# A change to a kernel

A Trainium2 kernel in raw Bass. Each change is traced through the code before it is run; then its result is given, and at the end why.

## The inputs

From the reference program:

~~~python
kernel_name = 'mk_gnn_resnorm_d2_gnn_r8_ab39b9'
~~~

The reference program's inputs, by name, type and shape:

~~~text
x: float32 [1024, 512]
src: int32 [16384]
dst: int32 [16384]
edge_weight: float32 [16384]
L0_gnn_W_gcn: float32 [2, 512, 512]
L0_gnn_b_gcn: float32 [2, 512]
L0_gnn_W_mlp: float32 [2, 512, 512]
L0_gnn_b_mlp: float32 [2, 512]
L1_gnn_W1: float32 [512, 512]
L1_gnn_b1: float32 [512]
L1_gnn_W2: float32 [512, 512]
L1_gnn_b2: float32 [512]
~~~

## The kernel

This version passes the check below. Parts that the changes do not touch are left out, as marked.

~~~python
from contextlib import ExitStack
import concourse.bass as bass
from concourse import mybir
F32 = mybir.dt.float32
F32R = mybir.dt.float32r
BF16 = mybir.dt.bfloat16
I32 = mybir.dt.int32
U8 = mybir.dt.uint8
ALU = mybir.AluOpType
ACT = mybir.ActivationFunctionType
AX = mybir.AxisListType
P = 128
BANK = 512
SLOPE = 0.01
EPS = 1e-5
WINDOW = 12
REGION = 52
PITCH = 64
SLACK = 16
G = 16
R = 2
def gnn_resnorm(nc, x, src, dst, weight, wg, bg, wm, bm, w1, b1, w2, b2, out):
    N, D = x.shape
    E = src.shape[0]
    NB = N // P
    KD = D // P
    CH = E // P
    HALF = NB // 2
    COLS = NB * WINDOW
    NR = -(-(N - WINDOW + 1) // REGION)
    PER = E // N
    assert D == BANK and CH == P and N == 2 * BANK and NB == 8 and KD == 4 and CH * PER == N * PER * CH // N
    STEP = N // CH
    closing = [min(CH - 1, -(-(REGION * (r + 1) + SLACK) // STEP) - 1) for r in range(NR)]
# ... lines 35 to 37 left out
    AHEAD = 5
    LATE_END = NR - 1 - AHEAD
    BOUNDARIES = [(1, 4), (5, 8), (9, 12), (13, 14), (15, 16), (17, 17), (18, 19)]
    assert NR == 20
    BATCHES, b0 = [], 0
# ... lines 43 to 46 left out
    NBATCH = len(BATCHES)
    batch_of = {b: n for n, (b, _) in enumerate(BATCHES)}
    with ExitStack() as ctx:
        start = (nc.sbuf_base + 31) // 32 * 32
        KB = 1024
        ADJ, ATH, B1, B2, WA, WB, SM = (start + k * KB for k in (0, 64, 96, 128, 160, 176, 192))
        SIZES = {F32: 4, F32R: 4, I32: 4, BF16: 2}
        cursor = {}
        def at(name, region, shape, dtype):
            size = SIZES[dtype]
            for n in shape[1:]:
                size *= n
            offset = cursor.get(region, region)
            cursor[region] = offset + (size + 31) // 32 * 32
            return nc.alloc_sbuf_tensor_at(name, shape, dtype, offset=offset)
        def again(region, skip=0):
            cursor[region] = region + skip
        adj = at("adj", ADJ, [P, NB, N], F32)
        cnt = at("cnt", ADJ, [P, NB, N], F32R)
# ... lines 66 to 85 left out
        sel, hot = [], []
        for n, region in enumerate((B1, B1, B2)):
            if n == 2:
                again(B2, 16 * KB)
# ... lines 90 to 109 left out
        again(B2, 16 * KB)
        late_ends = at("late_ends", B2, [P, 2, NB, NR - 1 - LATE_END, WINDOW], F32)
        again(B2)
        bias_rows = at("bias_rows", B2, [3, D], F32)
# ... lines 114 to 138 left out
        bg_raw = at("bg_raw", SM, [P, KD], F32)
        bg_parts = at("bg_parts", SM, [P, KD, 2], F32R)
        flags = at("flags", SM, [1, 8], I32)
        off_row = at("off_row", SM, [1, P], I32)
        none = at("none", SM, [P, P], BF16)
        ones3 = at("ones3", SM, [3, P], F32)
        base_row = at("base_row", SM, [1, P], F32)
        step_row = at("step_row", SM, [1, P], F32)
        cursor[SM] -= 12 * P
        bias_bc = at("bias_bc", SM, [P, D], F32)
        deg_acc = at("deg_acc", SM, [P, NB, REGION], F32)
        LAST = len(BOUNDARIES) - 1
        SUMMED = BOUNDARIES[LAST - 1][1] + 1
        LATE = cursor[SM]
        ramp4 = at("ramp4", SM, [P, 4, P], BF16)
        tables = at("tables", SM, [P, 5, CH, R], BF16)
        src_i = at("src_i", SM, [P, P], I32)
        w_e = at("w_e", SM, [P, P], F32)
        dst_f = at("dst_f", SM, [P, P], F32)
        ramp = at("ramp", SM, [P, P], F32)
        dst_i = at("dst_i", SM, [P, P], I32)
        hi_i = at("hi_i", SM, [P, P], I32)
        lo_i = at("lo_i", SM, [P, P], I32)
        hi_f = at("hi_f", SM, [P, P], F32)
        lo_f = at("lo_f", SM, [P, P], F32)
        rel_f = at("rel_f", SM, [P, P], F32)
        col_f = at("col_f", SM, [P, P], F32)
        w_rest = at("w_rest", SM, [P, P], F32)
        assert cursor[SM] <= nc.sbuf_usable_end, (cursor[SM], nc.sbuf_usable_end)
        cursor[SM] = LATE
        tmp = at("tmp", SM, [P, 3, BANK], F32)
        col_scale = at("col_scale", SM, [P, N], F32)
        assert cursor[SM] <= nc.sbuf_usable_end
        cursor[SM] = LATE
        cnt_sums = at("cnt_sums", SM, [P, N], F32)
        used = [0]
        def columns(n):
            used[0] += n
            assert used[0] <= 200
            return small[:, used[0] - n:used[0]]
        deg, dinv, dis, power = columns(8), columns(8), columns(8), columns(8)
        deg_pos, deg_safe, deg1 = columns(8), columns(8), columns(8)
        deg_most, deg_last = columns(8), columns(8)
        bias_t, b1_t = columns(4), columns(4)
        stats, mean_var, rstd, shift = columns(12), columns(4), columns(4), columns(2)
        pidx, base_low, base_high, base = columns(1), columns(1), columns(1), columns(1)
        over_high, over_low, spill, off, off_sum = columns(1), columns(1), columns(1), columns(1), columns(1)
        ones_col = columns(1)
        bounds, jumps, jumped = columns(NR - 1), columns(NR - 1), columns(NR - 1)
        max_row = small[0:1, 199:200]
        psum = ctx.enter_context(nc.psum_tensor("psum", [P, 8, BANK], F32))
        flat_bytes = psum.rearrange("p b n -> p (b n)").bitcast(U8)
        WIDE = (4, 5, 6, 7)
        ring = []
        fillers = {3: [("wgt0", 0, 0, KD)], 10: [("wgt0", 1, 0, KD), ("wgt0", 2, 0, KD)], 15: [("wgt0", 3, 0, KD)],
                   27: [("wc0", 0, 0, KD)], 31: [("wc0", 1, 0, KD), ("prep", 4, 0, KD)], 34: [("wc0", 2, 0, 2)],
                   40: [("wc0", 2, 2, KD), ("wc0", 3, 0, 2)], 47: [("wc0", 3, 2, KD), ("bias0", 0, 0, KD)],
                   53: [("biasb0", 0, 0, KD), ("wgt1", 0, 0, KD), ("wgt1", 1, 0, KD)],
                   60: [("wgt1", 2, 0, KD), ("wgt1", 3, 0, KD)], 66: [("bias1", 0, 0, KD)],
                   73: [("biasb1", 0, 0, KD), ("wc1", 0, 0, 2)], 79: [("wc1", 0, 2, KD)], 86: [("wc1", 1, 0, 2)],
                   92: [("wc1", 1, 2, KD)], 99: [("wc1", 2, 0, 2)], 105: [("wc1", 2, 2, 3)], 112: [("wc1", 2, 3, KD)],
                   CH - 1: [("wc1", 3, 0, KD)]}
        stops = sorted(set(closing) | set(fillers))
        filling = [(name, i) for c in sorted(fillers) for name, i, k0, k1 in fillers[c] if k1 == KD]
        loads = {15: [16], 31: [32], 47: [48, 64], 73: [80], 86: [96], 105: [112]}
        ring += [("prep", 0, 5), ("prep", 1, 6), ("prep", 2, 7), ("prep", 3, 4)]
        n_fill = [0]
        def in_ring(name, i, banks):
            ring.append((name, i, banks[n_fill[0] % len(banks)]))
            n_fill[0] += 1
        for name, i in filling:
            in_ring(name, i, WIDE)
        for j in range(NB):
            in_ring("at", j, WIDE)
        for name, count in (("at_b", NB), ("dinvb", 2), ("g1_b", KD)):
            for i in range(count):
                in_ring(name, i, WIDE)
        ring += [("g1_a", f, f) for f in range(KD)]
        n_fill[0] = 0
        for name, count in (("deg1", 1), ("h1", 2 * KD), ("y1", NB), ("disb", 2), ("h2", NB), ("g2", 2 * KD),
                            ("h3", 2 * KD), ("y3", NB), ("h4", NB)):
            for i in range(count):
                in_ring(name, i, range(8))
        place = {(name, i): b for name, i, b in ring}
        def bank(name, i=0):
            return psum[:, place[(name, i)], :]
        def sets_made(n):
            return 5 * (n + 1)
        def buffer_of(n):
            return max(0, n - 2) % 3
        def first_of(n):
            return BATCHES[n][0] if n < 3 else 0
        ends_of = [b + n - 1 for b, n in BATCHES]
        def batch_is_used(eng, n):
            if ends_of[n] in closing:
                eng.wait_ge(region_done, closing.index(ends_of[n]) + 1)
            else:
                eng.wait_ge(batch_used, sum(1 for c in ends_of[:n + 1] if c not in closing))
        def copies(r):
            return sum(4 if q % 2 else 2 for q in range(r + 1))
        def ends_at(kind, b0, b1):
            if b0 > LATE_END:
                return late_ends[:, kind, :, b0 - LATE_END - 1:b1 - LATE_END, :]
            return bass.AP(tensor=(cnt if kind else adj), offset=REGION * (b0 + AHEAD) + WINDOW,
                           ap=[[NB * N, P], [N, NB], [REGION, b1 + 1 - b0], [1, WINDOW]])
        sem = lambda name: ctx.enter_context(nc.semaphore(name))
        dst_in, src_in, w_in = sem("dst_in"), sem("src_in"), sem("w_in")
# ... lines 246 to 257 left out
        made, batch_used = sem("made"), sem("batch_used")
        region_done, head_added, evacuated = sem("region_done"), sem("head_added"), sem("evacuated")
        summed, deg_summed, deg_made = sem("summed"), sem("deg_summed"), sem("deg_made")
        adj_ready = sem("adj_ready")
        gen_ready, gen_done, gen_added, gen_step = sem("gen_ready"), sem("gen_done"), sem("gen_added"), sem("gen_step")
        gen_turned = sem("gen_turned")
        deg_ready, pow_ready, dinv_ready = sem("deg_ready"), sem("pow_ready"), sem("dinv_ready")
        wm_high_ready, wm_low_ready = sem("wm_high_ready"), sem("wm_low_ready")
        bg_high, bg_split = sem("bg_high"), sem("bg_split")
# ... lines 267 to 286 left out
        def _(sp):
# ... lines 288 to 292 left out
            sp.dma_start(wm_raw[:], wm[0].rearrange(by_k, p=P)).then_inc(wm_in, 16)
            with nc.allow_non_contiguous_dma(reason="bias columns"):
                sp.dma_start(bg_raw[:], bg[0].rearrange("(k p) -> p k", p=P)).then_inc(bg_in, 16)
                sp.dma_start(b1_t, b1.rearrange("(k p) -> p k", p=P)).then_inc(b1_in, 16)
            sp.dma_start(bias_rows[2:3, :], bm[0:1, :]).then_inc(bm_in, 16)
            sp.wait_ge(done["wgt0"], KD)
# ... lines 299 to 319 left out
        def _(pool):
# ... lines 321 to 324 left out
            pool.iota(base_high, [[0, 1]], base=SLACK, channel_multiplier=STEP, **loose).then_inc(consts, 1)
            pool.iota(bounds, [[REGION, NR - 1]], base=REGION, channel_multiplier=0, **loose).then_inc(consts, 1)
            pool.memset(jumps[:, 0::2], float(2 * BANK - REGION)).then_inc(consts, 1)
            pool.memset(jumps[:, 1::2], float(-2 * BANK - REGION)).then_inc(consts, 1)
            pool.iota(ramp4[:], [[0, 4], [1, P]], base=0, channel_multiplier=0, **loose).then_inc(consts, 1)
            pool.memset(none[:], 0.0).then_inc(consts, 1)
# ... lines 331 to 333 left out
            def split_bg(l):
                pool.wait_ge(bg_in, 16 * (l + 1))
                if l == 1:
                    pool.wait_ge(done["bias0"], 1)
                pool.tensor_copy(bg_parts[:, :, 0], bg_raw[:]).then_inc(bg_high, 1)
                pool.wait_ge(bg_high, l + 1)
                pool.tensor_tensor(bg_parts[:, :, 1], bg_raw[:], bg_parts[:, :, 0].bitcast(F32),
                                   ALU.subtract).then_inc(bg_split, 1)
            def to_power(safe, res, count):
                pool.tensor_tensor(res, safe, power[:, 0:count], ALU.pow).then_inc(pow_ready, 1)
            def sum_regions(n):
                pool.wait_ge(head_added, 2 * n + 1)
                region = lambda r: adj[:, :, REGION * r:REGION * (r + 1)]
                for r in range(BOUNDARIES[n - 1][1] + 1 if n else 1, BOUNDARIES[n][1] + 1):
                    if r > 1:
                        pool.wait_ge(summed, r - 1)
                    pool.tensor_tensor(deg_acc[:], region(0) if r == 1 else deg_acc[:], region(r), ALU.add)\
                        .then_inc(summed, 1)
            split_bg(0)
            sum_regions(0)
            split_bg(1)
            for n in range(1, LAST):
                sum_regions(n)
            pool.wait_ge(deg_ready, 1)
            to_power(deg_safe, dinv, NB)
            def add_loops(counts, read):
                diag = bass.AP(tensor=counts, offset=0, ap=[[NB * N, P], [N + P, NB], [1, P]])
                pool.tensor_tensor(diag, diag.bitcast(F32), ident[:].unsqueeze(1).broadcast_to([P, NB, P]),
                                   ALU.add).then_inc(diag_added, 1)
                pool.wait_ge(diag_added, 1)
                pool.tensor_tensor(cnt_sums[:], read[:, 0, :], read[:, 1, :], ALU.add).then_inc(sums_added, 1)
                for h in range(2, NB):
                    pool.wait_ge(sums_added, h - 1)
                    pool.tensor_tensor(cnt_sums[:], cnt_sums[:], read[:, h, :], ALU.add).then_inc(sums_added, 1)
            pool.wait_ge(adj_ready, 1)
            pool.wait_ge(evacuated, copies(NR - 1))
            pool.wait_ge(x_low_made, NB)
            uncovered = pool.value_load(flags[0:1, 0:1], min_val=0, max_val=1)
            with pool.If(uncovered > 0):
                add_loops(cnt_all, cnt_all[:])
            with pool.Else():
                add_loops(cnt, cnt[:].bitcast(F32))
            pool.wait_ge(taken["deg1"], 1)
            to_power(deg1, dis, NB)
            def to_rstd(b, count):
                pool.wait_ge(var_ready, count)
                r = rstd[:, 2 * (b % 2):2 * (b % 2) + 2]
                pool.tensor_tensor(r[:, 1:2], r[:, 0:1], power[:, 0:1], ALU.pow).then_inc(rstd_ready, 1)
# ... lines 382 to 384 left out
            for b in range(NB):
                pool.wait_ge(x1_low_made, NB)
                pool.tensor_tensor(xs[:, b, :], xs[:, b, :], bias_bc[:], ALU.add).then_inc(rested, 1)
            for b in range(NB):
                to_rstd(b, NB + b + 1)
        @block.scalar
        def _(act):
            def copy(dest, source, **kw):
                return act.activation(dest, source, ACT.Copy, **kw)
            act.wait_ge(prep_done, 1)
            copy(tables[:, 0], bank("prep", 0)[:, 0:P].unsqueeze(2).broadcast_to([P, P, R])).then_inc(low_ready, 1)
            act.wait_ge(prep_done, 2)
            copy(tables[:, 2], bank("prep", 1)[:, 0:P].unsqueeze(2).broadcast_to([P, P, R]))\
                .then_inc(first_term_ready, 1)
            act.wait_ge(prep_done, 4)
            copy(tables[:, 1], bank("prep", 3)[:, 0:P].unsqueeze(2).broadcast_to([P, P, R])).then_inc(column_ready, 1)
            act.wait_ge(rest_ready, 1)
            copy(tables[:, 3], w_rest[:].unsqueeze(2).broadcast_to([P, P, R])).then_inc(second_term_ready, 1)
            def split_wm(l, ks):
                act.wait_ge(wm_next_in if l else wm_in, 16)
                if l == 1:
                    act.wait_ge(done["bias0"], 1)
                for k in ks:
                    copy(wm_high[:, k, :], (wm_next if l else wm_raw)[:, k, :]).then_inc(wm_high_ready, 1)
            def evacuate(r):
                d0 = REGION * r
                slot = psum[:, 2 * (r % 2):2 * (r % 2) + 2, :].rearrange("p k (h d) -> p k h d", d=PITCH)
                act.wait_ge(region_done, r + 1)
                if r % 2 == 0:
                    d1 = min(d0 + PITCH, N)
                else:
                    d1 = min(d0 + REGION, N)
                for n, (b0, b1) in enumerate(BOUNDARIES):
                    if b0 + AHEAD == r:
                        act.wait_ge(head_added, 2 * (n + 1))
                lead = WINDOW if r % 2 else 0
                copy(adj[:, :, d0 + lead:d1], slot[:, 0, :, lead:d1 - d0]).then_inc(evacuated, 1)
                copy(cnt[:, :, d0 + lead:d1], slot[:, 1, :, lead:d1 - d0]).then_inc(evacuated, 1)
                if r % 2:
                    last = min(r + 1, NR - 1)
                    for kind in range(2):
                        ends = bass.AP(tensor=psum, offset=(2 * (r % 2) + kind) * BANK,
                                       ap=[[8 * BANK, P], [PITCH, NB], [REGION, last + 1 - r], [1, WINDOW]])
                        copy(ends_at(kind, r, last), ends).then_inc(evacuated, 1)
            def upper_fill(name, i):
                act.wait_ge(done[name], i + 1)
                if name.startswith("biasb"):
                    if name == "biasb0":
                        copy(bias_t, bank(name)[:, 0:KD]).then_inc(taken[name], 1)
                    else:
                        copy(bias_bc[:], bank(name)).then_inc(taken[name], 1)
                elif name.startswith("bias"):
                    if name == "bias1":
                        act.wait_ge(done["biasb0"], 1)
                    copy(bias_rows[0:2, :], bank(name)[0:2, :]).then_inc(taken[name], 1)
                else:
                    dest = {"wgt0": wgt_high, "wgt1": wgt_high, "wc0": wca_high, "wc1": wcb_high}[name]
                    copy(dest[:, i, :], bank(name, i)).then_inc(high_made[name], 1)
            for c in stops:
                if c in closing:
                    evacuate(closing.index(c))
                for name, i, k0, k1 in fillers.get(c, []):
                    if k1 == KD and name != "prep":
                        upper_fill(name, i)
                if c == 3:
                    split_wm(0, range(3))
                if c == closing[0]:
                    split_wm(0, range(3, KD))
                if c == 47:
                    split_wm(1, range(KD))
            def upper_at(name, h, j):
                act.wait_ge(done[name], j + 1)
                if name == "at" and j == 0:
                    act.wait_ge(done["wc1"], KD)
                copy(at_high[:, h * HALF:(h + 1) * HALF, j * P:(j + 1) * P],
                     bank(name, j).rearrange("p (b n) -> p b n", b=HALF)).then_inc(high_made[name], 1)
            def upper_x(j):
                if j == 0:
                    act.wait_ge(x_in, 16)
                    act.wait_ge(dinv_ready, 1)
                copy(x_high[:, j, :], x_raw[:, j, :], scale=dinv[:, j:j + 1]).then_inc(x_high_made, 1)
            upper_at("at", 0, 0)
            for j in range(NB):
                upper_x(j)
                if j + 1 < NB:
                    upper_at("at", 0, j + 1)
            for j in range(NB):
                upper_at("at_b", 1, j)
            for f in range(KD):
                act.wait_ge(done["g1_a"], f + 1)
                copy(g1_high[:, f, 0:BANK], bank("g1_a", f)).then_inc(high_made["g1_a"], 1)
            for f in range(KD):
                act.wait_ge(done["g1_b"], f + 1)
                copy(g1_high[:, f, BANK:], bank("g1_b", f)).then_inc(high_made["g1_b"], 1)
            def bias_row(n):
                act.wait_ge(taken["h1"], n + 1)
                act.activation(tmp[:, n % 3, :], tmp[:, n % 3, :], ACT.Identity,
                               bias=bias_t[:, n % KD:n % KD + 1]).then_inc(h1_biased, 1)
            def upper_row(n):
                h, f = divmod(n, KD)
                act.wait_ge(leaked, n + 1)
                copy(h1_high[:, f, h * BANK:(h + 1) * BANK], tmp[:, n % 3, :]).then_inc(row_high, 1)
            for n in range(2 * KD):
                bias_row(n)
# ... lines 489 to 491 left out
            for i in range(NB):
                act.wait_ge(done["y1"], i + 1)
                copy(y1_high[:, i, :], bank("y1", i), scale=dinv[:, i:i + 1]).then_inc(high_made["y1"], 1)
            for i in range(NB):
                act.wait_ge(shift_ready, i + 1)
                act.activation(xs[:, i, :], tmp[:, i % 3, :], ACT.Identity, bias=shift[:, i % 2:i % 2 + 1],
                               scale=rstd[:, 2 * (i % 2) + 1:2 * (i % 2) + 2]).then_inc(x1_ready, 1)
                act.wait_ge(x1_ready, i + 1)
                copy(x1_high[:, i, :], xs[:, i, :], scale=dis[:, i:i + 1]).then_inc(x1_high_made, 1)
            act.wait_ge(w1_in, 16)
            for k in range(KD):
                copy(w1_high[:, k, :], w1_raw[:, k, :]).then_inc(w1_high_made, 1)
            act.wait_ge(w2_in, 16)
            for k in range(KD):
                copy(w2_high[:, k, :], w2_raw[:, k, :]).then_inc(w2_high_made, 1)
            for n in range(2 * KD):
                h, f = divmod(n, KD)
                act.wait_ge(done["g2"], n + 1)
                copy(g2_high[:, f, h * BANK:(h + 1) * BANK], bank("g2", n)).then_inc(high_made["g2"], 1)
            act.wait_ge(b1_in, 16)
            for n in range(2 * KD):
# ... lines 513 to 516 left out
                act.wait_ge(h3_biased, n + 1)
                copy(h3_high[:, f, h * BANK:(h + 1) * BANK], row).then_inc(row_high, 1)
            for i in range(NB):
                act.wait_ge(done["y3"], i + 1)
                copy(y3_high[:, i, :], bank("y3", i), scale=dis[:, i:i + 1]).then_inc(high_made["y3"], 1)
        @block.tensor
        def _(pe):
            order = {(name, i): n for n, (name, i, _) in enumerate(ring)}
            def claim(name, i=0):
                b = place[(name, i)]
                for other, k, c in reversed(ring[:order[(name, i)]]):
                    if c == b:
                        if other == "prep":
                            if k in (0, 3):
                                pe.wait_ge(low_ready if k == 0 else column_ready, 1)
                            elif k == 1:
                                pe.wait_ge(weights_ready, 3)
                            else:
# ... lines 535 to 537 left out
                        break
                return psum[:, b, :]
            def turn(dest, blocks):
                for n, b in enumerate(blocks):
                    ins = pe.transpose(dest[:, n * P:(n + 1) * P], b, ident[:])
                return ins
            def split_product(dest, stationary, moving, first=True, end=True, ready=None):
                pairs = []
                for k, ((sh, sl), (mh, ml)) in enumerate(zip(stationary, moving)):
                    pairs += [(k, sh, mh)]
                    pairs += [(k, sl, mh)] if sl is not None else []
                    pairs += [(k, sh, ml)] if ml is not None else []
                seen = -1
                for n, (k, s, m) in enumerate(pairs):
                    if ready is not None and k != seen:
                        ready(k)
                        seen = k
                    ins = pe.matmul(dest, s, m, start=first and n == 0, stop=end and n == len(pairs) - 1,
                                    skip_group_check=True)
                return ins
# ... lines 558 to 568 left out
            def load_offsets(c0):
                own = regs[c0 % (2 * G):c0 % (2 * G) + G]
                pe.load(own, off_row[0:1, c0:c0 + G])
                for j, r in enumerate(own):
                    offsets[c0 + j] = pe.snap(r, min_val=0, max_val=4 * (2 * BANK + REGION - 1),
                                              guaranteed_mod_val=0, out_of_modulus=4)
            def window(c, kind):
                return flat_bytes[:, bass.ds(offsets[c] + 4 * kind * BANK, 4 * BANK)].bitcast(F32)\
                    .rearrange("p (h d) -> p h d", d=PITCH)[:, :, 0:WINDOW]
            def clear(r):
                if r >= 2:
                    pe.wait_ge(evacuated, copies(r - 2))
                zeros = ramp4[:].rearrange("p q c -> p (q c)")
                for kind in range(2):
# ... lines 583 to 590 left out
            def where(c):
                n = max(k for k, (b, _) in enumerate(BATCHES) if b <= c)
                return buffer_of(n), c - BATCHES[n][0] + first_of(n)
            def chunk(c):
                buf, own = where(c)
                stationary = sel[buf][:, own, :]
                sums = [window(c, kind) for kind in range(2)]
                for w in sums:
                    pe.lower_ap(w)
                for k in range(4):
                    moving = hot[buf][:, k, own, :].rearrange("p (h d) -> p h d", d=WINDOW)
                    ins = pe.matmul(sums[1 if k == 0 else 0], stationary, moving,
                                    start=False, stop=False, skip_group_check=True)
                return ins
# ... lines 605 to 649 left out
            for c in range(CH):
# ... lines 651 to 656 left out
                if c in closing:
                    ins.then_inc(region_done, 1)
                elif c in ends_of:
                    ins.then_inc(batch_used, 1)
# ... lines 661 to 681 left out
            def turn_adjacency(name, h, j):
                if name == "at":
                    last = min(NR - 1, (P * (j + 1) - 1) // REGION)
                    pe.wait_ge(head_added, 2 * (1 + min(n for n, (_, b1) in enumerate(BOUNDARIES) if b1 >= last)))
                turn(claim(name, j), [adj[:, hb, j * P:(j + 1) * P] for hb in range(h * HALF, (h + 1) * HALF)])\
                    .then_inc(done[name], 1)
            def at_parts(h, j):
                s, c = slice(h * HALF, (h + 1) * HALF), slice(j * P, (j + 1) * P)
                return at_high[:, s, c], at_low[:, s, c]
            def spread(name, h, scales):
                b = claim(name, h)
                for n in range(HALF):
                    hb = h * HALF + n
                    ins = pe.matmul(b[:, n * P:(n + 1) * P], scales[:, hb:hb + 1].broadcast_to([P, P]), ident[:],
                                    start=True, stop=True)
                ins.then_inc(done[name], 1)
            for j in range(3):
                turn_adjacency("at", 0, j)
            pe.wait_ge(evacuated, copies(NR - 1))
            for j in range(NB):
                pe.wait_ge(low_made["at"], j + 1)
# ... lines 703 to 728 left out
            def feature_rows(name, wh, wl, gh, gl, ready):
                for n in range(2 * KD):
                    h, f = divmod(n, KD)
                    s, c = slice(f * P, (f + 1) * P), slice(h * BANK, (h + 1) * BANK)
                    split_product(claim(name, n), [(wh[:, k, s], wl[:, k, s]) for k in range(KD)],
                                  [(gh[:, k, c], gl[:, k, c]) for k in range(KD)],
                                  ready=ready(h) if f == 0 else None).then_inc(done[name], 1)
            def node_rows(name, hh, hl, wh, wl, rows):
                for i in range(NB):
                    s = slice(i * P, (i + 1) * P)
                    split_product(claim(name, i), [(hh[:, k, s], hl[:, k, s]) for k in range(KD)],
                                  [(wh[:, k, :], wl[:, k, :]) for k in range(KD)],
                                  ready=(lambda k: pe.wait_ge(row_low, rows + KD * (i // HALF) + k + 1))
                                  if i % HALF == 0 else None).then_inc(done[name], 1)
# ... lines 743 to 772 left out
            def sum_rows(exact):
                for i in range(NB):
                    s = slice(i * P, (i + 1) * P)
                    if exact:
                        ops = [(cnt[:, j, s], None) for j in range(NB)], \
                              [(y3_high[:, j, :], y3_low[:, j, :]) for j in range(NB)]
                    else:
                        ops = [(cnt_all[:, j, s], None) for j in range(NB)], \
                              [(y3_high[:, j, :].bitcast(F32), y3_low[:, j, :].bitcast(F32)) for j in range(NB)]
                    split_product(claim("h4", i), *ops,
                                  ready=(lambda j: pe.wait_ge(low_made["y3"], j + 1)) if i == 0 else None)\
                        .then_inc(done["h4"], 1)
# ... lines 785 to 798 left out
        def _(dve):
            steps = {"prep": 0, "norm": 0}
            def then(ins):
                steps["prep"] += 1
                ins.then_inc(prep, 1)
                return steps["prep"]
            def after(count):
                dve.wait_ge(prep, count)
# ... lines 807 to 828 left out
            after(b)
            dve.tensor_tensor(off, off_sum, base, ALU.add).then_inc(edge_ready, 1)
            after(a)
            dve.wait_ge(edge_ready, 2)
            dve.scalar_tensor_tensor(out=col_f[:], in0=hi_f[:], scalar=float(WINDOW), in1=rel_f[:],
                                     op0=ALU.mult, op1=ALU.add).then_inc(edge_ready, 1)
            dve.wait_ge(prep_done, 3)
            dve.tensor_scalar(off_row[:], bank("prep", 2)[0:1, 0:P], 4.0, None, ALU.mult).then_inc(off_ready, 1)
            def make(n, k):
# ... lines 838 to 851 left out
                else:
                    dve.wait_ge(made, sets_made(n - 1) + 2)
                    ins = dve.tensor_tensor(sums(k - 1), sums(0), column(k, COLS), ALU.mult)
                ins.then_inc(made, 1)
            def check_windows():
                a = then(dve.tensor_reduce(over_high, rel_f[:], AX.X, ALU.max))
                b = then(dve.tensor_reduce(over_low, rel_f[:], AX.X, ALU.min))
                after(a)
                a = then(dve.tensor_scalar(over_high, over_high, float(1 - WINDOW), None, ALU.add))
                after(a)
                dve.scalar_tensor_tensor(out=spill, in0=over_low, scalar=-1.0, in1=over_high,
                                         op0=ALU.mult, op1=ALU.max).then_inc(spill_ready, 1)
            def take_flag():
                dve.wait_ge(prep_done, 5)
# ... lines 866 to 870 left out
                after(b)
                a = then(dve.tensor_scalar(step_row[:, 0:P - 1], step_row[:, 0:P - 1], float(-WINDOW), None, ALU.add))
                after(a)
                a = then(dve.tensor_tensor(step_row[:], step_row[:], bank("prep", 4)[0:1, 0:P], ALU.max))
                after(a)
                a = then(dve.tensor_reduce(max_row, step_row[:], AX.X, ALU.max))
                after(a)
                dve.tensor_scalar(flags[0:1, 0:1], max_row, 0.0, None, ALU.is_gt).then_inc(flag_ready, 1)
            dve.wait_ge(consts, 8)
            dve.wait_ge(low_ready, 1)
# ... lines 881 to 887 left out
            dve.wait_ge(second_term_ready, 1)
            dve.tensor_tensor(tables[:, 4], w_rest[:].unsqueeze(2).broadcast_to([P, P, R]), tables[:, 3],
                              ALU.subtract).then_inc(weights_ready, 3)
            make(0, 3)
            dve.wait_ge(weights_ready, 3)
            make(0, 4)
            def add_ends(n):
                b0, b1 = BOUNDARIES[n]
                dve.wait_ge(evacuated, copies(b1))
                for kind, sums in enumerate((adj, cnt)):
                    into = bass.AP(tensor=sums, offset=REGION * b0,
                                   ap=[[NB * N, P], [N, NB], [REGION, b1 + 1 - b0], [1, WINDOW]])
                    ends = ends_at(kind, b0, b1)
                    if kind:
                        dve.tensor_tensor(into, into.bitcast(F32), ends.bitcast(F32), ALU.add).then_inc(head_added, 1)
                    else:
                        dve.tensor_tensor(into, into, ends, ALU.add).then_inc(head_added, 1)
            def lower(name, i, dest, tile, high, scale=1.0):
                dve.wait_ge(high_made[name], i + 1)
                dve.scalar_tensor_tensor(out=dest, in0=tile, scalar=scale, in1=high.bitcast(F32),
                                         op0=ALU.mult, op1=ALU.subtract).then_inc(low_made[name], 1)
            def lower_fill(name, i):
                parts = {"wgt0": (wgt_high, wgt_low), "wgt1": (wgt_high, wgt_low), "wc0": (wca_high, wca_low),
                         "wc1": (wcb_high, wcb_low)}
                if name in parts:
                    high, low = parts[name]
                    lower(name, i, low[:, i, :], bank(name, i), high[:, i, :])
            def lower_wm(l):
                for k in range(KD):
                    dve.wait_ge(wm_high_ready, KD * l + k + 1)
                    dve.tensor_tensor(wm_low[:, k, :], (wm_next if l else wm_raw)[:, k, :],
                                      wm_high[:, k, :].bitcast(F32), ALU.subtract).then_inc(wm_low_ready, 1)
            def make_all(n):
                for k in range(5):
                    make(n, k)
            make_all(1)
            make_all(2)
            make(3, 0)
            lower_fill("wgt0", 0)
            for k in range(1, 5):
                make(3, k)
            lower_fill("wgt0", 1)
            lower_fill("wgt0", 2)
            lower_wm(0)
            lower_fill("wgt0", 3)
            make_all(4)
            check_windows()
            lower_fill("wc0", 0)
            make(5, 0)
            make(5, 1)
            lower_fill("wc0", 1)
            for k in range(2, 5):
                make(5, k)
            take_flag()
            lower_fill("wc0", 2)
            add_ends(0)
            make_all(6)
            lower_fill("wc0", 3)
            make(7, 0)
            lower_wm(1)
            for i in range(2):
                lower_fill("wgt1", i)
            for k in range(1, 5):
                make(7, k)
            for i in range(2, KD):
                lower_fill("wgt1", i)
            add_ends(1)
            make_all(8)
            make(9, 0)
            make(9, 1)
            add_ends(2)
            for k in range(2, 5):
                make(9, k)
            lower_fill("wc1", 0)
            lower_fill("wc1", 1)
            uncovered = dve.value_load(flags[0:1, 0:1], min_val=0, max_val=1)
            add_ends(3)
            add_ends(4)
            lower_fill("wc1", 2)
            add_ends(5)
            dve.wait_ge(summed, SUMMED - 1)
            dve.tensor_reduce(deg_most, deg_acc[:], AX.X, ALU.add).then_inc(deg_summed, 1)
            add_ends(LAST)
            with dve.If(uncovered > 0):
                dve.wait_ge(deg_summed, 1)
                dve.wait_ge(evacuated, copies(NR - 1))
                dve.wait_ge(head_added, 2 * len(BOUNDARIES))
                dve.memset(adj[:], 0.0).then_inc(gen_added, 1)
                dve.memset(cnt_all[:], 0.0).then_inc(gen_added, 1)
                dve.tensor_copy(gen_src[:], src_i[:]).then_inc(gen_ready, 1)
                for q in range(BANK // P):
                    dve.tensor_scalar(gen_ramp[:, q * P:(q + 1) * P], ramp4[:, 0, :], float(q * P), None, ALU.add)\
                        .then_inc(gen_step, 1)
                dve.wait_ge(gen_turned, 1)
                dve.tensor_copy(gen_tab[:].rearrange("p a c -> p (a c)"), psum[:, 0, 0:3 * P]).then_inc(gen_step, 1)
                dve.wait_ge(gen_step, 5)
                dve.wait_ge(gen_added, 2)
                with dve.Fori(0, 2) as hf:
                    with dve.Fori(0, NB) as hb:
                        with dve.Fori(0, CH) as c:
                            n = (hf * NB + hb) * CH + c
                            col = bass.ds(c, 1)
                            dve.tensor_scalar(gen_sel[:], ramp4[:, 0, :], gen_tab[:, 1, col], None, ALU.is_equal)
                            dve.tensor_scalar(gen_hot[:, 0, :], gen_ramp[:], gen_tab[:, 0, col],
                                              gen_tab[:, 2, col], ALU.is_equal, ALU.mult)
                            dve.tensor_scalar(gen_hot[:, 1, :], gen_ramp[:], gen_tab[:, 0, col], None,
                                              ALU.is_equal).then_inc(gen_ready, 1)
                            dve.wait_ge(gen_done, n + 1)
                            for kind, sums in enumerate((adj, cnt_all)):
                                into = sums[:, bass.ds(hb, 1), bass.ds(hf * BANK, BANK)]\
                                    .rearrange("p a n -> p (a n)")
                                dve.tensor_tensor(into, into, psum[:, kind, :], ALU.add).then_inc(gen_added, 1)
                            dve.wait_ge(gen_added, 2 * n + 4)
                        dve.tensor_scalar(gen_tab[:, 1, :], gen_tab[:, 1, :], -float(P), None, ALU.add)\
                            .then_inc(gen_step, 1)
                        dve.wait_ge(gen_step, 6 + hf * (NB + 2) + hb)
                    dve.tensor_scalar(gen_tab[:, 1, :], gen_tab[:, 1, :], float(N), None, ALU.add)\
                        .then_inc(gen_step, 1)
                    dve.tensor_scalar(gen_tab[:, 0, :], gen_tab[:, 0, :], -float(BANK), None, ALU.add)\
                        .then_inc(gen_step, 1)
                    dve.wait_ge(gen_step, 5 + (hf + 1) * (NB + 2))
                dve.tensor_reduce(deg, adj[:], AX.X, ALU.add).then_inc(deg_made, 1)
            with dve.Else():
                dve.wait_ge(head_added, 2 * LAST + 1)
                dve.tensor_reduce(deg_last, adj[:, :, REGION * SUMMED:], AX.X, ALU.add).then_inc(deg_summed, 1)
                dve.wait_ge(deg_summed, 2)
                dve.tensor_tensor(deg, deg_most, deg_last, ALU.add).then_inc(deg_made, 1)
            dve.sem_inc(adj_ready, 1)
            def step(ins):
                steps["norm"] += 1
                ins.then_inc(norm, 1)
                dve.wait_ge(norm, steps["norm"])
            dve.wait_ge(deg_made, 1)
            step(dve.tensor_scalar(deg_pos, deg, 0.0, None, ALU.is_gt))
            dve.tensor_scalar(deg_safe, deg, 1.2e-38, None, ALU.max).then_inc(deg_ready, 1)
            def lower_at(name, h, j):
                s, c = slice(h * HALF, (h + 1) * HALF), slice(j * P, (j + 1) * P)
                lower(name, j, at_low[:, s, c], bank(name, j).rearrange("p (b n) -> p b n", b=HALF), at_high[:, s, c])
            def lower_x(j):
                dve.wait_ge(x_high_made, j + 1)
                dve.scalar_tensor_tensor(out=x_low[:, j, :], in0=x_raw[:, j, :], scalar=dinv[:, j:j + 1],
                                         in1=x_high[:, j, :].bitcast(F32), op0=ALU.mult, op1=ALU.subtract)\
                    .then_inc(x_low_made, 1)
            dve.wait_ge(pow_ready, 1)
            dve.tensor_tensor(dinv, dinv, deg_pos, ALU.mult).then_inc(dinv_ready, 1)
            lower_fill("wc1", 3)
            lower_at("at", 0, 0)
            for j in range(NB):
                lower_x(j)
                if j + 1 < NB:
                    lower_at("at", 0, j + 1)
            for j in range(NB):
                lower_at("at_b", 1, j)
            for f in range(KD):
                lower("g1_a", f, g1_low[:, f, 0:BANK], bank("g1_a", f), g1_high[:, f, 0:BANK])
            for h in range(2):
                dve.wait_ge(done["dinvb"], h + 1)
                if h == 0:
                    dve.wait_ge(region_done, NR)
                dve.tensor_copy(col_scale[:, h * BANK:(h + 1) * BANK], bank("dinvb", h)).then_inc(taken["dinvb"], 1)
            for f in range(KD):
                lower("g1_b", f, g1_low[:, f, BANK:], bank("g1_b", f), g1_high[:, f, BANK:])
            dve.wait_ge(done["deg1"], 1)
            dve.tensor_copy(deg1, bank("deg1")[:, 0:NB]).then_inc(taken["deg1"], 1)
            rows = [0, 0]
            def scale_row(name, n):
                r = rows[0]
                rows[0] += 1
                h = n // KD
                dve.wait_ge(done[name], n + 1)
                if r >= 3:
                    dve.wait_ge(row_low, r - 2)
                dve.tensor_tensor(tmp[:, r % 3, :], bank(name, n), col_scale[:, h * BANK:(h + 1) * BANK],
                                  ALU.mult).then_inc(taken[name], 1)
            def lower_row(dest, high, n):
                r = rows[1]
                rows[1] += 1
                h, f = divmod(n, KD)
                c = slice(h * BANK, (h + 1) * BANK)
                dve.wait_ge(row_high, r + 1)
                dve.tensor_tensor(dest[:, f, c], tmp[:, r % 3, :], high[:, f, c].bitcast(F32),
                                  ALU.subtract).then_inc(row_low, 1)
            dve.wait_ge(taken["dinvb"], 2)
            def leak_row(n):
                row = tmp[:, n % 3, :]
                dve.wait_ge(h1_biased, n + 1)
                dve.scalar_tensor_tensor(out=row, in0=row, scalar=SLOPE, in1=row, op0=ALU.mult,
                                         op1=ALU.max).then_inc(leaked, 1)
            for n in range(2 * KD):
                scale_row("h1", n)
# ... lines 1078 to 1087 left out
            def moments(b, z):
                st, mv = stats[:, 6 * (b % 2):6 * (b % 2) + 6], mean_var[:, 2 * (b % 2):2 * (b % 2) + 2]
                step(dve.bn_stats(st, z))
                step(dve.bn_aggr(mv, st))
                dve.tensor_scalar(rstd[:, 2 * (b % 2):2 * (b % 2) + 1], mv[:, 1:2], EPS, None, ALU.add)\
                    .then_inc(var_ready, 1)
            def normalize(b, z, count):
                dve.wait_ge(rstd_ready, count)
                return dve.tensor_scalar(xs[:, b, :], z, mean_var[:, 2 * (b % 2):2 * (b % 2) + 1],
                                         rstd[:, 2 * (b % 2) + 1:2 * (b % 2) + 2], ALU.subtract, ALU.mult)
            def shift_of(b):
                dve.wait_ge(rstd_ready, b + 1)
                if b >= 2:
                    dve.wait_ge(x1_ready, b - 1)
                dve.scalar_tensor_tensor(out=shift[:, b % 2:b % 2 + 1], in0=mean_var[:, 2 * (b % 2):2 * (b % 2) + 1],
                                         scalar=-1.0, in1=rstd[:, 2 * (b % 2) + 1:2 * (b % 2) + 2],
                                         op0=ALU.mult, op1=ALU.mult).then_inc(shift_ready, 1)
            def z_of(b):
                return tmp[:, b % 3, :]
            def lower_x1(b):
                dve.wait_ge(x1_high_made, b + 1)
                dve.scalar_tensor_tensor(out=x1_low[:, b, :], in0=xs[:, b, :], scalar=dis[:, b:b + 1],
                                         in1=x1_high[:, b, :].bitcast(F32), op0=ALU.mult, op1=ALU.subtract)\
                    .then_inc(x1_low_made, 1)
            dve.wait_ge(x_again_in, 16)
            for b in range(NB):
# ... lines 1114 to 1118 left out
                dve.scalar_tensor_tensor(out=z_of(b), in0=bank("h2", b), scalar=dinv[:, b:b + 1], in1=bias_bc[:],
                                         op0=ALU.mult, op1=ALU.add).then_inc(taken["h2"], 1)
                if b:
                    shift_of(b - 1)
                dve.wait_ge(taken["h2"], b + 1)
                step(dve.scalar_tensor_tensor(out=z_of(b), in0=z_of(b), scalar=SLOPE, in1=z_of(b), op0=ALU.mult,
                                              op1=ALU.max))
                step(dve.tensor_tensor(z_of(b), z_of(b), xs[:, b, :], ALU.add))
                moments(b, z_of(b))
                if b:
# ... lines 1129 to 1131 left out
            def lower_w(high_sem, low_sem, raw, high, low):
                for k in range(KD):
                    dve.wait_ge(high_sem, k + 1)
                    dve.tensor_tensor(low[:, k, :], raw[:, k, :], high[:, k, :].bitcast(F32),
                                      ALU.subtract).then_inc(low_sem, 1)
# ... lines 1137 to 1149 left out
            for b in range(NB):
# ... lines 1151 to 1154 left out
                dve.scalar_tensor_tensor(out=z_of(b), in0=bank("h4", b), scalar=dis[:, b:b + 1], in1=xs[:, b, :],
                                         op0=ALU.mult, op1=ALU.add).then_inc(taken["h4"], 1)
                dve.wait_ge(taken["h4"], b + 1)
                moments(b, z_of(b))
                normalize(b, z_of(b), NB + b + 1).then_inc(out_ready, 1)
INPUTS = ["x", "src", "dst", "edge_weight", "L0_gnn_W_gcn", "L0_gnn_b_gcn", "L0_gnn_W_mlp", "L0_gnn_b_mlp",
          "L1_gnn_W1", "L1_gnn_b1", "L1_gnn_W2", "L1_gnn_b2"]
def kernel(**inputs):
# ... lines 1163 to 1167 left out
    for name in INPUTS:
        a = np.ascontiguousarray(inputs[name])
        arrays[f"in_{name}"] = a
        args.append(nc.dram_tensor(f"in_{name}", a.shape, mybir.dt.from_np(a.dtype), kind="ExternalInput").ap())
    out = nc.dram_tensor("out", inputs["x"].shape, F32, kind="ExternalOutput").ap()
# ... lines 1173 to 1176 left out
~~~

## The check

Each version is built for the chip and then run in the instruction-level simulator with its race detector on. The run must end, and the outputs must be finite and agree with the reference within bounds. A version can fail by a data race, a semaphore race, a deadlock, NaN or inf, wrong values, a read of memory that it has not written, or a refusal by the build. The simulator fills memory that was never written with NaN and refuses most reads of bytes that still belong to an earlier tile.

## Change 1, to the kernel above

~~~diff
--- before.py
+++ after.py
@@ -178,7 +178,7 @@
             return small[:, used[0] - n:used[0]]
         deg, dinv, dis, power = columns(8), columns(8), columns(8), columns(8)
         deg_pos, deg_safe, deg1 = columns(8), columns(8), columns(8)
-        deg_most, deg_last = columns(8), columns(8)
+        deg_parts = columns(8 * 3).rearrange("p (h a) -> p h a", a=3)
         bias_t, b1_t = columns(4), columns(4)
         stats, mean_var, rstd, shift = columns(12), columns(4), columns(4), columns(2)
         pidx, base_low, base_high, base = columns(1), columns(1), columns(1), columns(1)
@@ -426,6 +426,18 @@
                         ends = bass.AP(tensor=psum, offset=(2 * (r % 2) + kind) * BANK,
                                        ap=[[8 * BANK, P], [PITCH, NB], [REGION, last + 1 - r], [1, WINDOW]])
                         copy(ends_at(kind, r, last), ends).then_inc(evacuated, 1)
+            def evacuate_last():
+                d18, d19 = REGION * (NR - 2), REGION * (NR - 1)
+                for n, (b0, b1) in enumerate(BOUNDARIES):
+                    if NR - 2 <= b0 + AHEAD < NR:
+                        act.wait_ge(head_added, 2 * (n + 1))
+                for kind, sums in enumerate((adj, cnt)):
+                    slots = [psum[:, 2 * (r % 2) + kind, :].rearrange("p (h d) -> p h d", d=PITCH) for r in range(2)]
+                    act.wait_ge(region_done, NR - 1)
+                    copy(sums[:, :, d18:d18 + PITCH], slots[0]).then_inc(evacuated, 1)
+                    act.wait_ge(region_done, NR)
+                    copy(sums[:, :, d19 + WINDOW:], slots[1][:, :, WINDOW:N - d19]).then_inc(evacuated, 1)
+                    copy(ends_at(kind, NR - 1, NR - 1), slots[1][:, :, 0:WINDOW].unsqueeze(2)).then_inc(evacuated, 1)
             def upper_fill(name, i):
                 act.wait_ge(done[name], i + 1)
                 if name.startswith("biasb"):
@@ -441,7 +453,9 @@
                     dest = {"wgt0": wgt_high, "wgt1": wgt_high, "wc0": wca_high, "wc1": wcb_high}[name]
                     copy(dest[:, i, :], bank(name, i)).then_inc(high_made[name], 1)
             for c in stops:
-                if c in closing:
+                if c == closing[NR - 1]:
+                    evacuate_last()
+                elif c in closing and c != closing[NR - 2]:
                     evacuate(closing.index(c))
                 for name, i, k0, k1 in fillers.get(c, []):
                     if k1 == KD and name != "prep":
@@ -964,12 +978,24 @@
             add_ends(3)
             add_ends(4)
             lower_fill("wc1", 2)
-            add_ends(5)
+            add_ends(LAST - 1)
             dve.wait_ge(summed, SUMMED - 1)
-            dve.tensor_reduce(deg_most, deg_acc[:], AX.X, ALU.add).then_inc(deg_summed, 1)
-            add_ends(LAST)
+            dve.tensor_reduce(deg_parts[:, :, 0:1], deg_acc[:], AX.X, ALU.add).then_inc(deg_summed, 1)
+            dve.wait_ge(evacuated, copies(NR - 3) + 2)
+            dve.tensor_reduce(deg_parts[:, :, 1:2], adj[:, :, REGION * SUMMED:], AX.X, ALU.add).then_inc(deg_summed, 1)
+            dve.wait_ge(evacuated, copies(NR - 3) + 3)
+            dve.tensor_reduce(deg_parts[:, :, 2:3], ends_at(0, *BOUNDARIES[LAST]), AX.XY, ALU.add)\
+                .then_inc(deg_summed, 1)
+            dve.wait_ge(deg_summed, 3)
+            dve.tensor_reduce(deg, deg_parts[:], AX.X, ALU.add).then_inc(deg_made, 1)
+            def degrees():
+                dve.wait_ge(deg_made, 1)
+                dve.tensor_scalar(deg_safe, deg, 1.2e-38, None, ALU.max).then_inc(deg_ready, 1)
+                dve.tensor_scalar(deg_pos, deg, 0.0, None, ALU.is_gt).then_inc(deg_made, 1)
             with dve.If(uncovered > 0):
-                dve.wait_ge(deg_summed, 1)
+                add_ends(LAST)
+                dve.wait_ge(deg_made, 1)
+                dve.wait_ge(summed, SUMMED - 1)
                 dve.wait_ge(evacuated, copies(NR - 1))
                 dve.wait_ge(head_added, 2 * len(BOUNDARIES))
                 dve.memset(adj[:], 0.0).then_inc(gen_added, 1)
@@ -1006,20 +1032,17 @@
                     dve.tensor_scalar(gen_tab[:, 0, :], gen_tab[:, 0, :], -float(BANK), None, ALU.add)\
                         .then_inc(gen_step, 1)
                     dve.wait_ge(gen_step, 5 + (hf + 1) * (NB + 2))
-                dve.tensor_reduce(deg, adj[:], AX.X, ALU.add).then_inc(deg_made, 1)
+                dve.tensor_reduce(deg, adj[:], AX.X, ALU.add).then_inc(gen_step, 1)
+                dve.wait_ge(gen_step, 5 + 2 * (NB + 2) + 1)
+                degrees()
             with dve.Else():
-                dve.wait_ge(head_added, 2 * LAST + 1)
-                dve.tensor_reduce(deg_last, adj[:, :, REGION * SUMMED:], AX.X, ALU.add).then_inc(deg_summed, 1)
-                dve.wait_ge(deg_summed, 2)
-                dve.tensor_tensor(deg, deg_most, deg_last, ALU.add).then_inc(deg_made, 1)
+                degrees()
+                add_ends(LAST)
             dve.sem_inc(adj_ready, 1)
             def step(ins):
                 steps["norm"] += 1
                 ins.then_inc(norm, 1)
                 dve.wait_ge(norm, steps["norm"])
-            dve.wait_ge(deg_made, 1)
-            step(dve.tensor_scalar(deg_pos, deg, 0.0, None, ALU.is_gt))
-            dve.tensor_scalar(deg_safe, deg, 1.2e-38, None, ALU.max).then_inc(deg_ready, 1)
             def lower_at(name, h, j):
                 s, c = slice(h * HALF, (h + 1) * HALF), slice(j * P, (j + 1) * P)
                 lower(name, j, at_low[:, s, c], bank(name, j).rearrange("p (b n) -> p b n", b=HALF), at_high[:, s, c])
@@ -1029,6 +1052,7 @@
                                          in1=x_high[:, j, :].bitcast(F32), op0=ALU.mult, op1=ALU.subtract)\
                     .then_inc(x_low_made, 1)
             dve.wait_ge(pow_ready, 1)
+            dve.wait_ge(deg_made, 2)
             dve.tensor_tensor(dinv, dinv, deg_pos, ALU.mult).then_inc(dinv_ready, 1)
             lower_fill("wc1", 3)
             lower_at("at", 0, 0)
~~~

### Trace

1. The hunks in order.
 - Columns: `deg_most`, `deg_last` (16 columns of `small`) become `deg_parts`, 24 columns viewed as [P, 8, 3].
 - ACT: new `evacuate_last()` reads PSUM banks 0 to 3, writes `adj`, `cnt` and `late_ends`, waits on `head_added` and `region_done`, and increments `evacuated`.
 - ACT stop loop: the stop of region 18 no longer evacuates; the stop of region 19 calls `evacuate_last()`.
 - DVE: three reductions into `deg_parts`, a fourth into `deg`, and `degrees()`, which sets `deg_safe` and `deg_pos`. `add_ends(LAST)` moves into both branches.
 - DVE If and Else: `gen_step` gains one increment; `deg_made` now reaches 2. The old `deg_pos` and `deg_safe` lines after the branches go.
 - DVE: `dve.wait_ge(deg_made, 2)` is added before the `dinv` product.

2. Space in `small`. Columns before the change: 32 + 24 + 16 + 8 + 22 + 4 + 5 + 1 + 57 = 169. The new total is 177. The assertion allows 200, and `max_row` sits at column 199. No overlap results.

3. Stops. NR is 20 and STEP is 8. `closing[17]` = (936+16)/8 − 1 = 118, `closing[18]` = 126 − 1 = 125, `closing[19]` = 127. Stop 125 has no filler. Stop 127 runs `evacuate_last()` and then `upper_fill("wc1", 3)`. Stops up to 118 still call `evacuate(r)` for r = 0 to 17, so `evacuated` stands at `copies(17)` = 9·6 = 54 beforehand.

4. Shapes in `evacuate_last`. d18 = 936, d19 = 988. `slots[0]` is bank `kind` and `slots[1]` bank 2+`kind`, the banks of regions 18 and 19 by `2 * (r % 2)`. First copy: 8×64 into columns 936:1000. Second: columns 1000:1024 from `[:, :, 12:36]`, 24 wide on both sides. Third: `ends_at(kind, 19, 19)` takes the late branch (19 > 14) with indices 4:5, giving [P, 8, 1, 12], and `unsqueeze(2)` matches it. The old `evacuate(18)` and `evacuate(19)` wrote the same columns.

5. Counts. Kind 0 gives 55, 56, 57; kind 1 gives 58, 59, 60; `copies(19)` = 60. Does any printed waiter need the old value 56 for region 18? `clear(18)` uses `copies(16)`, `clear(19)` uses `copies(17)` = 54, `add_ends(5)` uses 54, and the PE, Pool and `add_ends(LAST)` use 60. None uses `copies(18)`. Only ACT increments `evacuated`, and the Trainium skill's page on PSUM calls the ScalarE queue strict FIFO, so 56 means both body copies of `adj` and 57 its end copy.

6. Could ACT overwrite ends still to be added? `ends_at` for boundary (13, 14) lies in `adj` at 52·18+12 = 948:960 and 1000:1012. The condition `NR - 2 <= b0 + AHEAD < NR` picks b0 = 13, n = 3, so `act.wait_ge(head_added, 8)` holds back the writes. `add_ends(3)` on DVE comes before any new wait there, so it is reached. The later boundaries use `late_ends`.

7. PSUM. Bank 0 is read after `region_done` 19, while region 19 accumulates in banks 2 and 3, as the old code also allowed. Bank 1 and banks 2, 3 are read after `region_done` 20. The "at" transposes use banks 4 to 7, and `g1_a` in banks 0 to 3 follows `pe.wait_ge(evacuated, copies(NR - 1))`. No two engines meet in one bank on the printed lines.

8. The value of `deg`. SUMMED = 17 + 1 = 18. `deg_acc` holds regions 0 to 17, heads included, after `summed` ≥ 17. The second part sums `adj[:, :, 936:]` after `evacuated` 56, before any head is added there. The third sums `ends_at(0, 18, 19)` = `late_ends[:, 0, :, 3:5, :]`: index 3 was written by `evacuate(17)`, whose two ends are 17 and 18, and index 4 by copy 57, which the wait `copies(NR - 3) + 3` = 57 covers. Together these are the old body plus the heads that `add_ends(LAST)` would add. Nothing is counted twice, since the second reduction runs before that addition.

9. Operands. The outputs are [P, 8, 1] slices with step 3 and eight elements. `over_high` and `max_row` already take an X reduction with a trailing 1 in the output. The XY input is [P, 8, 2, 12] in SBUF, leaving 8 results. `adj` and `late_ends` are F32. These are legal for VectorE, which reduces along free dimensions.

10. DVE hazards. The Trainium skill's VectorE page says that a DRAIN does not make a same-engine read after write safe. `dve.wait_ge(deg_summed, 3)` follows the three writers of `deg_parts`; `dve.wait_ge(deg_made, 1)` precedes both readers of `deg`; the wait for `deg_made` 2 precedes the reader of `deg_pos`. Pool's read of `deg_safe` follows `deg_ready`. All four are closed by increments attached to the writers.

11. If branch. `deg` is rewritten after `deg_made` 1. `gen_step` is 4 + 1 + 2·10 = 25 before the reduction, and the wait for 25 + 1 = 26 matches. The `memset` of `adj` comes after `head_added` 14, so the moved `add_ends(LAST)` is finished. `degrees()` brings `deg_made` to 2 here as in Else.

12. Else branch. The old waits for `head_added` 13 and `deg_summed` 2 are gone, and `dve.sem_inc(adj_ready, 1)` now directly follows the `cnt` addition. Such an increment need not mean completion. Can Pool touch `cnt` too early? Pool also waits for `x_low_made` 8. `lower_x(7)` follows `lower_at("at", 0, 7)`, which waits on ACT's `high_made`, which waits on the PE's transpose for j = 7. There `last` = min(19, 1023//52 = 19) selects n = 6 and `head_added` 14, the increment of the `cnt` addition itself. Pool is therefore ordered after it by semaphores.

13. Deadlock. Does `add_ends(LAST)` after `degrees()` close a cycle? It needs `evacuated` 60, which needs `region_done` 20 and `head_added` 8. All hot sets up to batch 9 are made earlier on DVE, and `lower_fill("wc1", 2)` comes earlier too. Pool needs `deg_ready`, given before it, and DVE's wait on `pow_ready` comes after. The chain runs forward only.

14. Overlays. `late_ends` shares B2 with tensors in lines left out, and the waits of `sp` lines 299 to 319 are left out. `deg_made` 1 is now reached before `add_ends(LAST)` reads `late_ends`. No printed line on another engine waits on `deg_made`, so no finding follows. ACT's first `x_high` write follows `dinv_ready`, set by a DVE instruction later than that addition in a strict FIFO queue.

15. The removed `step(...)` lowers the `norm` count by one in both the increment and the wait, since `steps["norm"]` drives both.

16. Weighing: no step ends in a fault. The riskiest new access is Pool's `add_loops` on `cnt` after an `adj_ready` that no longer implies the addition; the wait for `x_low_made` 8, by way of `head_added` 14, closes it. The unseen overlay waits leave some doubt. The forecast is a pass.

Verdict before the run: it passes the check (chance of passing: 80 in 100).

### Result

The version passed the check. It also gave the right result on a Trainium2 chip.

## Why change 1 passed

A near version failed with a data race:

~~~text
RaceCondition: Single-core race (core 0)
WRITE(adj_49) without proper synchronization with prior op READ(adj_49) which is DVE instruction #107, but this WRITE is only synchronized with DVE instructions through #104.
Prior Instruction I-4089 : DVE TensorTensor wait:S[evacuated]>=44 out=[dt.float32@adj_49_set+676:[[8192, 128], [1024, 8], [52, 2], [1, 12]]] in=[dt.float32@adj_49_set+676:[[8192, 128], [1024, 8], [52, 2], [1, 12]], dt.float32@adj_49_set+948:[[8192, 128], [1024, 8], [52, 2], [1, 12]]] op=AluOpType.add  update:S[head_added]++1
[cut]
~~~

From that version to this one:

~~~diff
--- before.py
+++ after.py
@@ -429,4 +429,7 @@
             def evacuate_last():
                 d18, d19 = REGION * (NR - 2), REGION * (NR - 1)
+                for n, (b0, b1) in enumerate(BOUNDARIES):
+                    if NR - 2 <= b0 + AHEAD < NR:
+                        act.wait_ge(head_added, 2 * (n + 1))
                 for kind, sums in enumerate((adj, cnt)):
                     slots = [psum[:, 2 * (r % 2) + kind, :].rearrange("p (h d) -> p h d", d=PITCH) for r in range(2)]
~~~

The riskiest point is the reuse of `adj` columns as parking for ends. For boundary (13, 14), `ends_at` gives offset 52·18 + 12 = 948: columns 948:960 and 1000:1012. `add_ends(3)` reads these on DVE. `evacuate_last()` later overwrites them on ACT: 936:1000 from region 18 and 1000:1024 from region 19.

The loop `if NR - 2 <= b0 + AHEAD < NR:` selects b0 = 13, n = 3, and makes ACT wait for `head_added` 8, which covers both additions of `add_ends(3)`. Region completion alone does not order ACT after that DVE read. Before the change, the same test inside `evacuate(18)` gave this wait.

The near version lacks exactly this loop. Its message names a DVE add waiting `evacuated` >= 44 (`copies(14)`), with input `adj_49_set+948` of two runs of 12 at step 52, so it is the `adj` addition of `add_ends(3)`. The later write is cut off; it is likely the first ACT copy in `evacuate_last()`.

The rule, from the message and the code: a write by another engine must be ordered after the earlier read by a semaphore. The degree sum also holds: body columns are reduced after `evacuated` 56, and heads come from `late_ends` after 57, before `add_ends(LAST)` changes `adj`.

The trace in hindsight. Step 6 decided it: it found columns 948:960 and 1000:1012 and the wait for `head_added` 8, which the near run confirms as needed.

Step 16 is right that `adj_ready` no longer implies the addition on `cnt`: the old Else waited for `head_added` 13, only the `adj` addition, but its wait for `deg_summed` 2 covered a DVE reduction queued after the `cnt` addition in a strict FIFO queue, and that wait is gone.

Step 12 rests on left-out lines: the printed loop transposes only j = 0 to 2, so the call for j = 7 is inferred. The pass settles, for the simulator, the overlay doubt of step 14 and that ordering on the path run; the chip gave the right result as well. Which branch ran is not shown.

To carry over. When a per-region evacuation is merged into one routine, check that each wait guarding parked data in the destination columns moves with it, by matching the parked offsets against the columns the new copies write.
